# A change to a kernel

A Trainium2 kernel in raw Bass. Each change is traced through the code before it is run; then its result is given, and at the end why.

## The inputs

From the reference program:

~~~python
kernel_name = 'mk_gnn_preln_d2_gnn_r8_2e2e8d'
~~~

The reference program's inputs, by name, type and shape:

~~~text
x: float32 [6250, 160]
src: int32 [200000]
dst: int32 [200000]
edge_attr_3: float32 [200000, 3]
edge_attr_4: float32 [200000, 4]
edge_attr_64: float32 [200000, 64]
node_vec1: float32 [6250, 1]
L0_gnn_W_skip0: float32 [64, 96]
L0_gnn_W_skip1: float32 [32, 32]
L0_gnn_W_nl0: float32 [64, 64]
L0_gnn_W_nl1: float32 [32, 32]
L0_gnn_W_fc1: float32 [64, 64]
L0_gnn_W_fc2: float32 [64, 224]
L0_gnn_W_out_s: float32 [96, 96]
L0_gnn_W_out_v: float32 [128, 32]
L1_gnn_lin1_ws: float32 [64, 64]
L1_gnn_lin1_wv: float32 [32, 32]
L1_gnn_fc_w1: float32 [64, 64]
L1_gnn_fc_w2: float32 [64, 224]
L1_gnn_sc_ws: float32 [64, 96]
L1_gnn_sc_wv: float32 [32, 32]
L1_gnn_lin2_ws: float32 [96, 96]
L1_gnn_lin2_wv: float32 [128, 32]
~~~

## The kernel

This version passes the check below. Parts that the changes do not touch are left out, as marked.

~~~python
import numpy as np
import concourse.bass as bass
from concourse import mybir
from contextlib import ExitStack
FP32 = mybir.dt.float32
INT32 = mybir.dt.int32
ALU = mybir.AluOpType
ACT = mybir.ActivationFunctionType
AX = mybir.AxisListType
P = 125
NODES = 6250
EDGES = 200000
S_CH, V_CH = 64, 32
CH = S_CH + 3 * V_CH
NT = NODES // P
NB = 5
STEPS = NT // NB
G = 8
GROUPS = EDGES // (P * G)
HID = 64
WCOLS = 224
MSG = 96 + 3 * 128
OUT = 96 + 3 * V_CH
FEATS = 352
ROW = 256
SUMS = 2 * 97
X_ROUNDS = ((4, 5), (6, 7), (0, 1), (2, 3))
NEAR = 64
ACCS = 4
ACC_ROWS = NODES + 2 * P
LANES = 128
WINDOW = 128
ZERO_PARTS = 6
ZERO_COLS = ACC_ROWS * OUT // 128 // ZERO_PARTS
PAST_COLS = (ACC_ROWS - NODES) * OUT // 128
MAPS = CH + OUT
MAPS_A = MAPS - 2 * V_CH
BANK = 512
W_SS, W_VV, W_SV, W_DOT, W_CROSS = 0, 64, 96, 160, 192
def bc(ap, axis, n):
    ap = ap.unsqueeze(axis)
    shape = list(ap.shape)
    shape[axis] = n
    return ap.to_broadcast(shape)
def due(n, least=1):
    return not isinstance(n, int) or n >= least
def loop(engine, first, end, body, peel=1):
    for i in range(first, first + peel):
        body(i)
    with engine.Fori(first + peel, end) as i:
        body(i)
def exists(i):
    return not isinstance(i, int) or i >= 0
class Phase:
    pass
def allocate(nc, ctx):
    k = Phase()
    def sb(name, shape, dt=FP32):
        return ctx.enter_context(nc.sbuf_tensor(name, shape, dt))
    k.zero = sb("zero", [128, ZERO_COLS])
    k.zeroed = [ctx.enter_context(nc.semaphore(f"zeroed{l}")) for l in (0, 1)]
# ... lines 62 to 67 left out
    k.iota_row = sb("iota_row", [128, WINDOW])
# ... lines 69 to 82 left out
    k.banks = [ctx.enter_context(nc.psum_tensor(f"bank{n}", [128, BANK], FP32)) for n in range(8)]
    k.table = [nc.dram_tensor(f"table{l}", [NODES, CH], FP32).ap() for l in (0, 1)]
    k.x1 = nc.dram_tensor("x1", [P, NT * CH], FP32).ap()
    k.spans = nc.dram_tensor("spans", [GROUPS // 2, 8], FP32).ap()
    k.rhat = nc.dram_tensor("rhat", [P, GROUPS * G * 3], FP32).ap()
    k.acc = [[nc.dram_tensor(f"acc{l}_{n}", [ACC_ROWS, OUT], FP32).ap() for n in range(ACCS)]
             for l in (0, 1)]
    return k
def zero_part(engine, k, layer, n, m):
    view = k.acc[layer][n].rearrange("r c -> (r c)").rearrange("(p f) -> p f", p=128)
    engine.dma_start(view[:, m * ZERO_COLS:(m + 1) * ZERO_COLS], k.zero[:, :]).then_inc(k.zeroed[layer], 16)
def zero_past_nodes(engine, k, layer):
    rows = k.acc[layer][0][NODES:ACC_ROWS, :].rearrange("r c -> (r c)").rearrange("(p f) -> p f", p=128)
    engine.dma_start(rows, k.zero[:, 0:PAST_COLS]).then_inc(k.zeroed[layer], 16)
ZEROINGS = (ACCS - 1) * ZERO_PARTS + 1
def setup_phase(nc, k, w, ea3, attr, dst_col):
    ctx = ExitStack()
    with ctx:
        def sb(name, shape, dt=FP32):
            return ctx.enter_context(nc.sbuf_tensor(name, shape, dt))
        def sem(name):
            return ctx.enter_context(nc.semaphore(name))
        CHUNKS = 4
        EC = GROUPS * G // CHUNKS
# ... lines 107 to 111 left out
        PART = GROUPS // 2
# ... lines 113 to 136 left out
            sem("last"))
# ... lines 138 to 201 left out
        def _(act):
            for c in range(CHUNKS):
                act.wait_ge(s_sum, c + 1)
                if c:
                    act.wait_ge(s_unit, c)
                nc.scalar.activation(nrm[:, :], ss[:, :], ACT.Sqrt).then_inc(s_norm, 1)
        @block.tensor
        def _(pe):
            pe.wait_ge(s_mask, 5)
            pe.wait_ge(s_ends_p, 8)
            for c in range(8):
                nc.tensor.transpose(k.banks[c][0:PART, 0:P], ends_p[:, c, :], k.ident[0:P, 0:P]).then_inc(s_ends_ps, 1)
        @block.vector
        def _(dve):
# ... lines 216 to 251 left out
            def parts(x):
                return x.rearrange("p (e g) -> p e g", e=4)
            def near_parts(x):
                return x.rearrange("p (e g h) -> p e g h", e=4, h=2)
# ... lines 256 to 282 left out
            nc.vector.scalar_tensor_tensor(fits[:, :], widest[:, :], float(WINDOW), near_fits[:, :], ALU.is_lt,
                                           ALU.mult).then_inc(s_last, 1)
            dve.wait_ge(s_last, 6)
            nc.vector.scalar_tensor_tensor(k.narrow[:, :], least_step[:, :], 0.0, fits[:, :], ALU.is_ge, ALU.mult)
# ... lines 287 to 307 left out
def node_phase(nc, k, phase, x_in, x_out):
    combine, project = phase > 0, phase < 2
    ctx = ExitStack()
    with ctx:
        def sb(name, shape, dt=FP32):
            return ctx.enter_context(nc.sbuf_tensor(f"nodes{phase}_{name}", shape, dt))
        def sem(name):
            return ctx.enter_context(nc.semaphore(f"n{phase}_{name}"))
# ... lines 316 to 339 left out
        last = phase - 1
# ... lines 341 to 344 left out
        def upto(n, name):
            return n * len(order) + (order.index(name) + 1)
        PRE = "scaled" if phase == 2 else "pre"
        IN_USED = "x1" if combine else "cent"
        block = ctx.enter_context(nc.Block())
        def choose(engine, program):
            if phase < 2:
                program(ACCS if combine else 0)
                return
            narrow = engine.value_load(k.narrow[0:1, 0:1], min_val=0, max_val=1)
            with engine.If(narrow):
                program(2)
            with engine.Else():
                program(ACCS)
        @block.sync
        def _(sp):
            def program(copies):
                def load(n, b):
                    sp.dma_start(x[b][:, :, :].rearrange("p t c -> p (t c)"),
                                 x_in[:, bass.ds(n * (NB * CH), NB * CH)]).then_inc(in_dma[b], 16)
                    for a in range(copies):
                        sums = k.acc[last][a][0:NODES, :].rearrange("(p t) c -> p (t c)", p=P)
                        sp.dma_start(acc[b][:, a, :, :].rearrange("p t c -> p (t c)"),
                                     sums[:, bass.ds(n * (NB * OUT), NB * OUT)]).then_inc(in_dma[b], 16)
# ... lines 369 to 376 left out
        def _(dve):
            def program(copies):
                def both(i):
                    for b in (0, 1):
# ... lines 381 to 383 left out
                        if combine:
                            A, pre = acc[b], acc[b][:, 0, :, :]
                            if copies == 4:
                                nc.vector.tensor_tensor(A[:, 0:2, :, :].rearrange("p a t c -> p (a t c)"),
                                                        A[:, 0:2, :, :].rearrange("p a t c -> p (a t c)"),
                                                        A[:, 2:4, :, :].rearrange("p a t c -> p (a t c)"),
                                                        ALU.add).then_inc(dve_done, 1)
                                dve.wait_ge(dve_done, upto(n, "pairs"))
                            nc.vector.tensor_tensor(pre, pre, A[:, 1, :, :], ALU.add
                                                    ).then_inc(dve_done, 1 if copies == 4 else 2)
                            dve.wait_ge(dve_done, upto(n, "pre"))
                            if phase == 2:
                                nc.vector.tensor_tensor(
                                    pre, pre, bc(k.attr_c[:, bass.ds(n * NB, NB)], 2, OUT),
                                    ALU.mult).then_inc(dve_done, 1)
                            dve.wait_ge(gated, n + 1)
                            nc.vector.tensor_tensor(y[:, :, 0:S_CH], pre[:, :, 0:S_CH], gate[:, :, 0:S_CH],
                                                    ALU.mult).then_inc(dve_done, 1)
                            for c in range(3):
                                lo = S_CH + V_CH * c
                                ins = nc.vector.tensor_tensor(
                                    y[:, :, lo:lo + V_CH], pre[:, :, 96 + V_CH * c:96 + V_CH * (c + 1)],
                                    gate[:, :, S_CH:96], ALU.mult)
                            ins.then_inc(dve_done, 1)
                            dve.wait_ge(dve_done, upto(n, "vectors"))
                            if due(n):
                                dve.wait_ge(x1_stored, n * 16)
                            nc.vector.tensor_tensor(x1[:, :, :], x[b][:, :, :], y[:, :, :],
                                                    ALU.add).then_inc(dve_done, 1)
                            dve.wait_ge(dve_done, upto(n, "x1"))
                        if project:
                            nc.vector.tensor_reduce(sum_x[:, :], src[:, :, :], AX.X, ALU.add).then_inc(dve_done, 1)
                            dve.wait_ge(dve_done, upto(n, "sum_x"))
                            nc.vector.tensor_scalar(mean[:, :], sum_x[:, :], 1.0 / CH, None,
                                                    ALU.mult).then_inc(dve_done, 1)
                            dve.wait_ge(dve_done, upto(n, "mean"))
                            nc.vector.tensor_tensor(cent[:, :, :], src[:, :, :], bc(mean[:, :], 2, CH),
                                                    ALU.subtract).then_inc(dve_done, 1)
                            dve.wait_ge(dve_done, upto(n, "cent"))
                            nc.vector.tensor_tensor(square[:, :, :], cent[:, :, :], cent[:, :, :],
                                                    ALU.mult).then_inc(dve_done, 1)
                            dve.wait_ge(dve_done, upto(n, "square"))
                            nc.vector.tensor_reduce(sum_sq[:, :], square[:, :, :], AX.X, ALU.add).then_inc(dve_done, 1)
                            dve.wait_ge(dve_done, upto(n, "sum_sq"))
                            nc.vector.tensor_scalar(var[:, :], sum_sq[:, :], 1.0 / CH, 1e-5, ALU.mult,
                                                    ALU.add).then_inc(dve_done, 1)
                            dve.wait_ge(std_ready, n + 1)
                            nc.vector.reciprocal(rstd[:, :], std[:, :]).then_inc(dve_done, 1)
# ... lines 432 to 434 left out
                            nc.vector.scalar_tensor_tensor(h[:, :, :], cent[:, :, :], 0.0, bc(rstd[:, :], 2, CH),
                                                           ALU.max, ALU.mult).then_inc(dve_done, 1)
                loop(dve, 0, STEPS // 2, both)
            choose(dve, program)
        @block.scalar
        def _(act):
            def transposed_out(n):
                act.wait_ge(transposed, n + 1)
                for to, of, rows in ((hT_a, 0, 128), (hT_b, 2, V_CH)):
                    nc.scalar.activation(
                        to[:, 0:4, :].rearrange("r t p -> r (t p)"),
                        k.banks[of][0:rows, 0:4 * P], ACT.Copy).then_inc(hT_ready, 1)
                nc.scalar.activation(hT_a[:, 4, :], k.banks[1][:, 0:P], ACT.Copy).then_inc(hT_ready, 1)
                nc.scalar.activation(hT_b[:, 4, :], k.banks[1][0:V_CH, P:2 * P],
                                     ACT.Copy).then_inc(hT_ready, 1)
            def maps_out(n):
# ... lines 451 to 472 left out
                rows = k.table[phase].rearrange("(p t) c -> p t c", p=P)
                act.dma_start(rows[:, bass.ds(n * NB, NB), :], maps[:, :, 0:CH]).then_inc(table_stored, 16)
                rows = k.acc[phase][0][0:NODES, :].rearrange("(p t) c -> p t c", p=P)
                act.dma_start(rows[:, bass.ds(n * NB, NB), :], maps[:, :, CH:MAPS]).then_inc(skip_stored, 16)
            def both(i):
                for b in (0, 1):
# ... lines 479 to 503 left out
        if project:
            @block.tensor
            def _(pe):
                def step(n):
# ... lines 508 to 510 left out
                    for t in range(NB):
# ... lines 512 to 514 left out
                        ins = nc.tensor.transpose(k.banks[bank][0:V_CH, col:col + P], h[:, t, 128:CH],
                                                  k.ident[0:P, 0:P])
                    ins.then_inc(transposed, 1)
                    pe.wait_ge(hT_ready, (n + 1) * 4)
                    if due(n):
# ... lines 520 to 526 left out
def edge_phase(nc, k, layer, ef, idx, idx_rows, keycol, keys, vec, e0=None):
    ctx = ExitStack()
    with ctx:
        def sb(name, shape, dt=FP32):
            return ctx.enter_context(nc.sbuf_tensor(f"e{layer}_{name}", shape, dt))
        def two(name, shape, dt=FP32):
            return [sb(f"{name}{b}", shape, dt) for b in (0, 1)]
        def sem(name):
            return ctx.enter_context(nc.semaphore(f"e{layer}_{name}"))
        def sems(name, n=2):
            return [sem(f"{name}{m}") for m in range(n)]
# ... lines 538 to 541 left out
        vec_in = two("vec", [P, G, 3])
        hid = two("hid", [128, 4 * P])
        wts = two("wts", [P, G, WCOLS])
        xg = two("xg", [LANES, G, CH])
        msg = two("msg", [P, G, MSG])
        same_in = two("same", [P, G, WINDOW])
# ... lines 548 to 551 left out
        qs = two("q", [P, G, S_CH])
        y = sb("y", [P, G, 3, V_CH])
        d = sb("d", [P, G, 3, V_CH])
        dd = sb("dd", [P, G, V_CH])
        cross = sb("cross", [P, G, 6, V_CH])
# ... lines 557 to 575 left out
        relative = sb("relative", [P, G])
# ... lines 577 to 583 left out
        messages = sems("messages")
        w_psum, w_ready = sems("w_psum"), sems("w_ready")
        slotted, finished, keys_used = sem("slotted"), sem("finished"), sem("keys_used")
        turned_psum, turned_ready = sem("turned_psum"), sem("turned_ready")
# ... lines 588 to 599 left out
        q_ready, spread = slotted, finished
        if layer == 1:
            e0_in = sem("e0_in")
        level, side_level = sem("level"), sem("side_level")
        LAST = GROUPS // 2 - 1
        block = ctx.enter_context(nc.Block())
        def choose(engine, program):
            narrow = engine.value_load(k.narrow[0:1, 0:1], min_val=0, max_val=1)
            with engine.If(narrow):
                program(layer == 0, layer == 1)
            with engine.Else():
                program(False, False)
        def nth(i, b, q):
            return i * 4 + (2 * b + q // 2)
        def pair(i, b, q):
            return i * 8 + (4 * b + q)
        def rounds(i, b, r):
            return (i * 2 + b) * len(X_ROUNDS) + r
        def before(i, b):
            return (i, 0) if b else (i - 1, 1)
        @block.sync
        def _(sp):
            def program(x_window, windowed):
                def load_early(i, b):
                    g = i * 2 + b
                    if not x_window:
                        if due(i):
                            sp.wait_ge(gathered[b], i * (16 * G))
                        sp.dma_start(idx_in[b][0:P, :], idx[:, bass.ds(g * G, G)]).then_inc(indexed[b], 16)
                    if due(i):
                        sp.wait_ge(hid_psum[b], i)
                    sp.dma_start(ef_in[b][:, :], ef[bass.ds(g * 128, 128), :]).then_inc(features[b], 16)
                def load_vectors(i, b):
                    g = i * 2 + b
                    if windowed:
                        if due(i):
                            sp.wait_ge(messages[b], i)
                        sp.dma_start(key_in[b][:, :], keycol[:, bass.ds(g * G, G)]).then_inc(keyed[b], 16)
                        if due(i):
                            sp.wait_ge(spread, i * 2 + (b - 1))
                    else:
                        first = isinstance(i, int) and (i, b) == (1, 0)
                        if due(i):
                            sp.wait_ge(keys_used, 1 if first else i * 2 + (b - 2))
                    sp.dma_start(vec_in[b][:, :, :].rearrange("p g a -> p (g a)"),
                                 vec[:, bass.ds(g * (G * 3), G * 3)]).then_inc(loaded[b], 16)
                def load_keys(i, b):
                    g, b = i * 2 + (b - 1), 1 - b
                    col = keycol[:, bass.ds(g * G, G)]
                    row = keys[bass.ds(g, 1), :].to_broadcast([LANES, G * P])
                    if due(g, 2):
                        sp.wait_ge(keys_used, g - 1)
                    sp.dma_start(keyrow[b][:, :, :].rearrange("p g e -> p (g e)"), row).then_inc(keyed[b], 16)
                    sp.dma_start(key_in[b][:, :], col).then_inc(keyed[b], 16)
                def load_rows(i, b):
                    if due(i):
                        sp.wait_ge(hot_ready, i * 2 + (b - 1))
                    for h in (0, 1):
                        lo = h * (G // 2 * P)
                        sp.dma_start(row_of[b][h * NEAR:(h + 1) * NEAR, :],
                                     idx_rows[bass.ds(i * 2 + b, 1), lo:lo + G // 2 * P]
                                     .to_broadcast([NEAR, G // 2 * P])).then_inc(rows_in[b], 16)
                def load_window(i, b):
                    if due(i):
                        sp.wait_ge(x_psum, (i * 2 + (b - 1)) * len(X_ROUNDS))
                        sp.sem_inc(went_on, 1)
                    for h in (0, 1):
                        first = sp.value_load(k.near_i[0:1, bass.ds(i * 2 + b, 1), h:h + 1]
                                              .rearrange("p g h -> p (g h)"), min_val=0, max_val=NODES - NEAR)
                        sp.dma_start(xw[b][h * NEAR:(h + 1) * NEAR, :],
                                     k.table[layer][bass.ds(first, NEAR), :]).then_inc(window_in[b], 16)
                def store_window(i, b):
                    sp.wait_ge(sums_ready, i * 2 + (b + 1))
                    sp.sem_inc(went_on, 1)
                    if b:
                        sp.wait_ge(win_added[0], (i + 1) * 16)
                    elif due(i):
                        sp.wait_ge(win_added[1], i * 16)
                    sp.sem_inc(went_on, 1)
                    first = sp.value_load(k.base_i[0:1, bass.ds(i * 2 + b, 1)], min_val=0, max_val=NODES - 1)
                    sp.dma_start(k.acc[layer][1][bass.ds(first, WINDOW), :],
                                 win_outs[b][:, :]).then_inc(win_added[b], 16)
# ... lines 682 to 719 left out
                if layer == 0:
                    sp.wait_ge(k.zeroed[1], 16 * (ZERO_PARTS + 1 if x_window else ZEROINGS))
            choose(sp, program)
        @block.gpsimd
        def _(pool):
            def program(x_window, windowed):
                def gather(i, b, j):
                    pool.indirect_dma_start(xg[b][:, j, :], None, k.table[layer],
                                            bass.IndirectOffsetOnAxis(ap=idx_in[b][:, j:j + 1], axis=0)
                                            ).then_inc(gathered[b], 16)
                def before_gathers(i, b):
                    pool.wait_ge(indexed[b], (i + 1) * 16)
                    if due(i):
                        pool.wait_ge(messages[b], i)
                    pool.sem_inc(passed, 1)
                def scatter(i, b, j):
                    if isinstance(i, int) and i + b + j == 0:
                        if layer == 0:
                            pool.wait_ge(k.zeroed[0], 16 * ZEROINGS)
                        pool.wait_ge(lanes_set, 1)
                    if j == 0:
                        pool.wait_ge(slotted, i * 2 + (b + 1))
                    if j >= ACCS:
                        pool.wait_ge(added[b][j - ACCS], (i + 1) * 16)
                    elif b:
                        pool.wait_ge(added[0][j + G - ACCS], (i + 1) * 16)
                    else:
                        if due(i):
                            pool.wait_ge(added[1][j + G - ACCS], i * 16)
                    pool.sem_inc(passed, 1)
                    pool.indirect_dma_start(k.acc[layer][j % ACCS],
                                            bass.IndirectOffsetOnAxis(ap=slot[b][:, j:j + 1], axis=0),
                                            outs[b][:, j, :], None, compute_op=ALU.add).then_inc(added[b][j], 16)
                def gathers_alone(i):
                    for b in (0, 1):
                        before_gathers(i, b)
                        for j in range(G):
                            gather(i, b, j)
                def scatters_alone(i):
                    for b in (0, 1):
                        for j in range(G):
                            scatter(i, b, j)
                def both(i):
                    for b in (0, 1):
                        before_gathers(i, b)
                        for j in range(G):
                            gather(i, b, j)
                            if exists(i - 2):
                                scatter(i - 2, b, j)
# ... lines 769 to 777 left out
                for b in (0, 1):
                    for j in range(G):
                        pool.wait_ge(added[b][j], (LAST + 1) * 16)
            choose(pool, program)
        @block.tensor
        def _(pe):
            def program(x_window, windowed):
                def fc1_of(i, b):
                    pe.wait_ge(features[b], (i + 1) * 16)
                    if due(i) or b:
                        pe.wait_ge(hid_ready[1 - b], i + b)
                    nc.tensor.matmul(hid_ps[:, 0:4 * P], fc1[:, :], ef_in[b][:, :], start=True,
                                     stop=True).then_inc(hid_psum[b], 1)
                def weights_of(i, b, q, j, t):
                    half, cols = 64 * (t // 4), (t % 4) * P
                    return nc.tensor.matmul(w_ps[q % 2][0:P, j * WCOLS:(j + 1) * WCOLS],
                                            hid[b][half:half + 64, cols:cols + P], fc2[half:half + 64, :],
                                            start=True, stop=True)
                def x_of(b, m, t):
                    half, cols = NEAR * (t // 4), (t % 4) * P
                    return nc.tensor.matmul(x_ps[0:P, m * CH:(m + 1) * CH],
                                            hot[b][half:half + NEAR, cols:cols + P],
                                            xw[b][half:half + NEAR, :], start=True, stop=True)
                def weights(i, b, q):
                    if q % 2:
                        return
                    if q == 0:
                        pe.wait_ge(hid_ready[b], i + 1)
                    if due(i) or b or q:
                        pe.wait_ge(w_ready[0], nth(i, b, q))
                        pe.wait_ge(w_ready[1], nth(i, b, q))
                    for j in (0, 1):
                        lower = weights_of(i, b, 0, j, q + j)
                        upper = weights_of(i, b, 1, j, G // 2 + q + j)
                    lower.then_inc(w_psum[0], 1)
                    upper.then_inc(w_psum[1], 1)
# ... lines 814 to 816 left out
                        pe.wait_ge(window_in[b], (i + 1) * 32)
                        pe.wait_ge(hot_ready, i * 2 + (b + 1))
                    if due(i) or b or q > 1:
                        pe.wait_ge(w_ready[q % 2], nth(i, b, q))
                    if due(i) or b or q:
                        pe.wait_ge(x_ready, rounds(i, b, q))
                    for j, t in enumerate(X_ROUNDS[q]):
                        w = weights_of(i, b, q, j, 2 * q + j)
                        x = x_of(b, j, t)
                    w.then_inc(w_psum[q % 2], 1)
                    x.then_inc(x_psum, 1)
                def turn(i, b, q):
                    if q == 0:
                        pe.wait_ge(messages[b], i + 1)
                    if due(i) or b or q:
                        pe.wait_ge(turned_ready, pair(i, b, q) * 2)
                    for j in (0, 1):
                        for c, (lo, size) in enumerate(((0, 96), (96, 128), (224, 128))):
                            ins = nc.tensor.transpose(turned_ps[j][0:size, c * P:(c + 1) * P],
                                                      msg[b][:, 2 * q + j, lo:lo + size], k.ident[0:P, 0:P])
                        ins.then_inc(turned_psum, 1)
                def map_pair(i, b, q):
                    pe.wait_ge(turned_ready, pair(i, b, q) * 2 + 2)
                    if due(i) or b or q:
                        pe.wait_ge(mapped_ready, pair(i, b, q))
                    for j in (0, 1):
                        to = mapped_ps[0:P, j * ROW:(j + 1) * ROW]
                        nc.tensor.matmul(to[:, 0:96], turned[j][0:96, 0, :], out_s[:, :], start=True, stop=True)
                        nc.tensor.matmul(to[:, 96:160], turned[j][:, 1, :], k.map_q[layer][:, :],
                                         start=True, stop=True)
                        ins = nc.tensor.matmul(to[:, 160:224], turned[j][:, 2, :], k.map_yz[layer][:, :],
                                               start=True, stop=True)
                    ins.then_inc(mapped_psum, 1)
                def sum_pair(i, b, q):
                    if q == 0:
                        pe.wait_ge(finished, i * 2 + (b + 1))
                    if due(i) or b or q:
                        pe.wait_ge(sums_ready, pair(i, b, q))
                    for j in (0, 1):
                        row = mapped[b][:, 2 * q + j, :].rearrange("p (h c) -> p h c", h=2)[:, :, 0:97]
                        ins = nc.tensor.matmul(sums_ps[0:P, j * SUMS:(j + 1) * SUMS], same[b][:, 2 * q + j, :],
                                               row, start=True, stop=True)
                    ins.then_inc(sums_psum, 1)
                def agg_window(i, b, j):
                    if j == 0:
                        pe.wait_ge(messages[b], i + 1)
                        pe.wait_ge(spread, i * 2 + (b + 1))
                        if due(i):
                            pe.wait_ge(win_agg[b], i)
                    ins = nc.tensor.matmul(agg_ps[b][:, 0:MSG], same_in[b][:, j, :], msg[b][:, j, :],
                                           start=j == 0, stop=j == G - 1)
                    if j == G - 1:
                        ins.then_inc(summed[b], 1)
                def transposes(i, b):
                    pe.wait_ge(win_agg[b], i + 1)
                    if due(i) or b:
                        pe.wait_ge(turned_ready, i * 2 + b)
                    for c in range(4):
                        lo = 0 if c == 0 else 96 + 128 * (c - 1)
                        ins = nc.tensor.transpose(win_T_ps[:, c * WINDOW:(c + 1) * WINDOW],
                                                  agg_sb[b][:, lo:lo + 128], k.ident[:, :])
                    ins.then_inc(turned_psum, 1)
                def map_window(i, b):
                    pe.wait_ge(turned_ready, i * 2 + (b + 1))
# ... lines 881 to 889 left out
                    for c in range(3):
                        lo = 96 + V_CH * c
                        ins = nc.tensor.matmul(win_out_ps[:, lo:lo + V_CH], winT[b][:, 1 + c, :], out_v[:, :],
                                               start=False, stop=c == 2)
                    ins.then_inc(sums_psum, 1)
                def windows(i, b, next_weights):
                    last = before(i, b)
                    for j in range(G):
                        agg_window(i, b, j)
                        if j % 2:
                            next_weights(j // 2)
                        if j == 2 and exists(last[0]):
                            transposes(*last)
                        if j == 5 and exists(last[0]):
                            map_window(*last)
# ... lines 905 to 918 left out
                def ahead(i, b, q):
                    if x_window:
                        weights_and_x(i, b, q)
                    else:
                        weights(i, b, q)
# ... lines 924 to 927 left out
                def slot(i, b, ahead_too=True):
                    def next_hidden():
                        if ahead_too:
                            fc1_of(i + 1, b)
                    def next_weights(q):
                        if ahead_too:
                            ahead(i + 1, b, q)
                    if windowed:
                        next_hidden()
                        windows(i, b, next_weights)
                    else:
                        pairs(i, b, next_hidden, next_weights)
                def both(i):
                    for b in (0, 1):
                        slot(i, b)
# ... lines 943 to 954 left out
        def _(act):
            def program(x_window, windowed):
                def hidden(i, b):
                    act.wait_ge(hid_psum[b], i + 1)
                    if layer == 0:
                        nc.scalar.activation(hid[b][:, :], hid_ps[:, 0:4 * P], ACT.Relu).then_inc(hid_ready[b], 1)
                    else:
                        nc.scalar.activation(hid[b][:, :], hid_ps[:, 0:4 * P], ACT.Silu,
                                             scale=HID ** -0.5).then_inc(hid_ready[b], 1)
                def weights(i, b, q):
                    if q == 0:
                        if due(i):
                            act.wait_ge(messages[b], i)
                    act.wait_ge(w_psum[q % 2], nth(i, b, q) + 1)
                    first = 2 * q if x_window else G // 2 * (q % 2) + 2 * (q // 2)
                    to = wts[b][:, first:first + 2, :]
                    of = w_ps[q % 2][0:P, 0:2 * WCOLS].rearrange("p (j w) -> p j w", j=2)
                    if layer == 1:
                        for j in (0, 1):
                            nc.scalar.activation(to[:, j, 0:W_SV], of[:, j, 0:W_SV], ACT.Copy,
                                                 scale=e0_all[:, bass.ds((i * 2 + b) * G + (first + j), 1)])
                        to, of = to[:, :, W_SV:WCOLS], of[:, :, W_SV:WCOLS]
                    nc.scalar.activation(to, of, ACT.Copy).then_inc(w_ready[q % 2], 1)
                def spread_q(i, b, tiles):
                    if 0 in tiles:
                        act.wait_ge(q_ready, i * 2 + (b + 1))
                    for j in tiles:
                        for c in range(3):
                            lo = 96 + 128 * c
                            ins = nc.scalar.activation(msg[b][:, j, lo:lo + S_CH], qs[b][:, j, :], ACT.Copy,
                                                       scale=vec_in[b][:, j, c:c + 1])
                    if G - 1 in tiles:
                        ins.then_inc(spread, 1)
                def x_out(i, b, r):
                    tiles = X_ROUNDS[r]
                    act.wait_ge(x_psum, rounds(i, b, r) + 1)
                    nc.scalar.activation(xg[b][0:P, tiles[0]:tiles[-1] + 1, :].rearrange("p j c -> p (j c)"),
                                         x_ps[0:P, 0:len(tiles) * CH], ACT.Copy).then_inc(x_ready, 1)
                def turned_out(i, b, q):
                    if due(i) or b or q:
                        act.wait_ge(mapped_psum, pair(i, b, q))
                    for j in (0, 1):
                        act.wait_ge(turned_psum, pair(i, b, q) * 2 + (j + 1))
                        nc.scalar.activation(turned[j][0:96, 0, :], turned_ps[j][0:96, 0:P], ACT.Copy)
                        nc.scalar.activation(turned[j][:, 1:3, :].rearrange("c m e -> c (m e)"),
                                             turned_ps[j][:, P:3 * P], ACT.Copy).then_inc(turned_ready, 1)
                def mapped_out(i, b, q):
                    if due(i):
                        act.wait_ge(sums_psum, pair(i - 1, b, q) + 1)
                    act.wait_ge(mapped_psum, pair(i, b, q) + 1)
                    nc.scalar.activation(
                        mapped[b][:, 2 * q:2 * q + 2, 0:224],
                        mapped_ps[0:P, :].rearrange("p (j c) -> p j c", j=2)[:, :, 0:224],
                        ACT.Copy).then_inc(mapped_ready, 1)
                def sums_out(i, b, q):
                    if due(i):
                        act.wait_ge(added[b][2 * q], i * 16)
                    if due(i):
                        act.wait_ge(added[b][2 * q + 1], i * 16)
                    act.wait_ge(sums_psum, pair(i, b, q) + 1)
                    sums = sums_ps[0:P, 0:2 * SUMS].rearrange("p (j h c) -> p j h c", j=2, h=2)
                    nc.scalar.activation(mass[b][:, 2 * q:2 * q + 2], sums[:, :, 1, 96], ACT.Copy)
                    nc.scalar.activation(outs[b][0:P, 2 * q:2 * q + 2, :].rearrange("p j (h c) -> p j h c", h=2),
                                         sums[:, :, :, 0:96], ACT.Copy).then_inc(sums_ready, 1)
                def window_steps(i, b):
                    def window_out():
                        act.wait_ge(summed[b], i + 1)
                        nc.scalar.activation(agg_sb[b][:, :], agg_ps[b][:, 0:MSG], ACT.Copy).then_inc(win_agg[b], 1)
                    def transposed_out():
                        act.wait_ge(turned_psum, i * 2 + (b + 1))
                        nc.scalar.activation(winT[b][:, :, :].rearrange("c m e -> c (m e)"), win_T_ps[:, :],
                                             ACT.Copy).then_inc(turned_ready, 1)
                    def rows_out():
                        act.wait_ge(sums_psum, i * 2 + (b + 1))
                        if due(i):
                            act.wait_ge(win_added[b], i * 16)
                        nc.scalar.activation(win_outs[b][:, :], win_out_ps[:, 0:OUT],
                                             ACT.Copy).then_inc(sums_ready, 1)
                    return window_out, transposed_out, rows_out
                def windows(i, b, next_weights, next_spread=True):
                    last = before(i, b)
                    after = (i + 1, 0) if b else (i, 1)
                    moves = window_steps(*last) if exists(last[0]) else ()
                    for q in range(4):
                        if q in (0, 1, 3) and moves:
                            moves[(0, 1, None, 2)[q]]()
                        next_weights(q)
                        if q < 3 and next_spread:
                            spread_q(*after, range(G)[3 * q:3 * q + 3])
# ... lines 1044 to 1057 left out
                def ahead(i, b, q):
                    weights(i, b, q)
                    if x_window:
                        x_out(i, b, q)
# ... lines 1062 to 1069 left out
                def slot(i, b, ahead_too=True):
                    def next_hidden():
                        if ahead_too:
                            hidden(i + 1, b)
                    def next_weights(q):
                        if ahead_too:
                            ahead(i + 1, b, q)
                    if windowed:
                        next_hidden()
                        windows(i, b, next_weights, next_spread=ahead_too or b == 0)
                    else:
                        pairs(i, b, next_hidden, next_weights)
                def both(i):
                    for b in (0, 1):
                        slot(i, b)
# ... lines 1085 to 1096 left out
        def _(dve):
            def program(x_window, windowed):
                tt = nc.vector.tensor_tensor
                def hot_of(i, b):
                    dve.wait_ge(rows_in[b], (i + 1) * 32)
                    if due(i):
                        dve.wait_ge(x_psum, (i * 2 + (b - 1)) * len(X_ROUNDS))
                    nc.vector.tensor_scalar(hot[b][:, :], row_of[b][:, :],
                                            k.near_rows[:, bass.ds(i * 2 + b, 1)], None,
                                            ALU.is_equal).then_inc(hot_ready, 1)
                def moved_of(i, b):
                    if due(i):
                        dve.wait_ge(sums_psum, i * 2 + (b - 1))
                    nc.vector.tensor_scalar(moved_in[b][:, :], k.iota_row[:, :],
                                            k.moved[:, bass.ds(i * 2 + b, 1)], None,
                                            ALU.is_equal).then_inc(moved_ready, 1)
                def products(i, b, last):
                    n = i * 2 + b
                    def reached(l):
                        dve.wait_ge(level, n * 3 + l)
                    W, X, M, e = wts[b], xg[b][0:P, :, :], msg[b], vec_in[b]
                    V = X[:, :, S_CH:CH].rearrange("p g (c m) -> p g c m", c=3)
                    if windowed:
                        MV = M[:, :, 96:MSG].rearrange("p g (c m) -> p g c m", c=3)[:, :, :, S_CH:128]
                    else:
                        MV = M[:, :, 160:FEATS].rearrange("p g (c m) -> p g c m", c=3)
                    dve.wait_ge(loaded[b], (i + 1) * 16)
                    for bank in (0, 1):
                        dve.wait_ge(w_ready[bank], nth(i, b, 2) + 1)
                    if x_window:
                        dve.wait_ge(x_ready, (i * 2 + (b + 1)) * len(X_ROUNDS))
                    else:
                        dve.wait_ge(gathered[b], (i + 1) * (16 * G))
                    if windowed:
                        if due(i):
                            dve.wait_ge(summed[b], i)
                        dve.wait_ge(keyed[b], (i + 1) * 16)
                        nc.vector.tensor_scalar(relative[:, :], key_in[b][:, :], k.base[0:P, bass.ds(n, 1)],
                                                None, ALU.subtract)
                        tt(qs[b][:, :, :], W[:, :, W_SV:W_DOT], X[:, :, 0:S_CH], ALU.mult).then_inc(q_ready, 1)
                    else:
                        if due(i):
                            dve.wait_ge(turned_psum, i * 16 + (8 * b - 8))
                        tt(M[:, :, 96:160], W[:, :, W_SV:W_DOT], X[:, :, 0:S_CH], ALU.mult)
                    tt(d[:, :, :, :], V, bc(e[:, :, :], 3, V_CH), ALU.mult)
                    tt(y[:, :, :, :], V, bc(W[:, :, W_CROSS:WCOLS], 2, 3), ALU.mult)
                    tt(M[:, :, 0:S_CH], W[:, :, W_SS:W_VV], X[:, :, 0:S_CH], ALU.mult)
                    tt(MV[:, :, :, 0:32], V, bc(W[:, :, W_VV:W_SV], 2, 3), ALU.mult).then_inc(level, 1)
                    if x_window and not last:
                        hot_of(i + 1, b)
                    reached(1)
                    tt(cross[:, :, 2:5:2, :], bc(y[:, :, 0, :], 2, 2), bc(e[:, :, 1:3], 3, V_CH), ALU.mult)
                    tt(cross[:, :, 1:4:2, :], bc(y[:, :, 2, :], 2, 2), bc(e[:, :, 0:2], 3, V_CH), ALU.mult)
                    tt(cross[:, :, 0, :], y[:, :, 1, :], bc(e[:, :, 2], 2, V_CH), ALU.mult)
                    tt(cross[:, :, 5, :], y[:, :, 1, :], bc(e[:, :, 0], 2, V_CH), ALU.mult)
                    ins = tt(dd[:, :, :], d[:, :, 0, :], d[:, :, 1, :], ALU.add)
                    ins.then_inc(level, 1)
                    if windowed:
                        tt(same_in[b][:, :, :], bc(k.iota_row[0:P, :], 1, G), bc(relative[:, :], 2, WINDOW),
                           ALU.is_equal)
                    reached(2)
                    tt(dd[:, :, :], dd[:, :, :], d[:, :, 2, :], ALU.add).then_inc(level, 1)
                    tt(MV[:, :, :, 32:64], cross[:, :, 0:3, :], cross[:, :, 3:6, :], ALU.subtract)
                    reached(3)
                    tt(M[:, :, 64:96], dd[:, :, :], W[:, :, W_DOT:W_CROSS], ALU.mult).then_inc(messages[b], 1)
                def finish(i, b):
                    dve.wait_ge(mapped_ready, pair(i, b, 4))
                    part = mapped[b][:, :, 96:128]
                    vectors = mapped[b][:, :, 128:224].rearrange("p g (c m) -> p g c m", c=3)
                    tt(by_e[:, :, :, :], bc(part, 2, 3), bc(kept[b][:, :, :], 3, V_CH),
                       ALU.mult).then_inc(side_level, 1)
                    dve.wait_ge(side_level, max(1, 2 * (i * 2 + b)) if isinstance(i, int) else i * 4 + 2 * b)
                    tt(vectors, vectors, by_e[:, :, :, :], ALU.add).then_inc(finished, 1)
                def same_keys(i, b):
                    keys_c = key_in[b][:, :]
                    dve.wait_ge(keyed[b], (i + 1) * 32)
                    if due(i):
                        dve.wait_ge(sums_psum, pair(i - 1, b, 4))
                    tt(same[b][:, :, :], keyrow[b][0:P, :, :], bc(keys_c, 2, P), ALU.is_equal)
                    nc.vector.tensor_scalar(away[b][:, :], keys_c, -1.0, k.trash[0:P, 0:1],
                                            ALU.mult, ALU.add).then_inc(keys_used, 1)
                def slots(i, b):
                    dve.wait_ge(sums_ready, pair(i, b, 4))
                    dve.wait_ge(keys_used, i * 2 + (b + 1))
                    nc.vector.scalar_tensor_tensor(move[b][:, :], mass[b][:, :], k.limit[:, 0:1], away[b][:, :],
                                                   ALU.is_lt, ALU.mult).then_inc(side_level, 1)
                    last = isinstance(i, int) and (i, b) == (LAST, 1)
                    dve.wait_ge(side_level, i * 4 + (2 * b + (2 if last else 3)))
                    nc.vector.tensor_scalar(slot[b][0:P, :], move[b][:, :], -1.0, k.trash[0:P, 0:1],
                                            ALU.mult, ALU.add).then_inc(slotted, 1)
                def both(i, last=False):
                    for b in (0, 1):
# ... lines 1189 to 1209 left out
                ins = nc.vector.memset(win_outs[1][:, :], 0.0)
                ins.then_inc(lanes_set, 1)
                if x_window:
                    hot_of(0, 0)
# ... lines 1214 to 1226 left out
_WEIGHTS = {
# ... lines 1228 to 1234 left out
def build(nc, t, out):
    ctx = ExitStack()
    with ctx:
        k = allocate(nc, ctx)
        w = {l: {name: t[full] for name, full in _WEIGHTS[l].items()} for l in (0, 1)}
        setup_phase(nc, k, w, t["ea3"], t["attr"], t["dst_col"])
        node_phase(nc, k, 0, t["x"], None)
        edge_phase(nc, k, 0, t["ef"], t["dst_col"], t["dst_row"], t["src_col"], t["src_row"], k.rhat)
        node_phase(nc, k, 1, t["x"], k.x1)
        edge_phase(nc, k, 1, t["ef"], t["src_col"], t["src_row"], t["dst_col"], t["dst_row"], t["e1"], t["e0"])
        node_phase(nc, k, 2, k.x1, out)
def kernel(**inputs):
# ... lines 1247 to 1249 left out
    def by_component(x):
        v = x[:, S_CH:].reshape(-1, V_CH, 3).transpose(0, 2, 1).reshape(-1, 3 * V_CH)
        return np.concatenate([x[:, :S_CH], v], 1)
    def by_tile(e):
        return e.reshape(GROUPS, G, P, -1).transpose(2, 0, 1, 3)
# ... lines 1255 to 1270 left out
    aps = {name: nc.dram_tensor(f"in_{name}", v.shape, mybir.dt.from_np(v.dtype), kind="ExternalInput").ap()
           for name, v in host.items()}
    out = nc.dram_tensor("out", [P, NT * CH], FP32, kind="ExternalOutput").ap()
# ... lines 1274 to 1279 left out
~~~

## The check

Each version is built for the chip and then run in the instruction-level simulator with its race detector on. The run must end, and the outputs must be finite and agree with the reference within bounds. A version can fail by a data race, a semaphore race, a deadlock, NaN or inf, wrong values, a read of memory that it has not written, or a refusal by the build. The simulator fills memory that was never written with NaN and refuses most reads of bytes that still belong to an earlier tile. The race detector takes semaphore waits and drains, with what follows from them, as order. Queue order serves between TensorE's matmuls and transposes, except in the row-tile case below; on another engine it does not order a compute instruction's write after an earlier compute instruction's read, whatever the distance. It also counts as data races, when nothing orders them, two engines on one PSUM bank and 32-partition quadrant, reads included; two matmuls from different row tiles of one tiling mode into one bank and quadrant; and two Pool instructions in which different Q7 cores both read or both write the same 16 partitions, the cores being counted from each operand's start partition. A wait on an engine's compute instruction covers its earlier compute instructions. Most reads of SBUF or PSUM bytes last written under another tensor's name are refused, padding included.

## Change 1, to the kernel above

~~~diff
--- before.py
+++ after.py
@@ -633,7 +633,7 @@
                     g = i * 2 + b
                     if windowed:
                         if due(i):
-                            sp.wait_ge(messages[b], i)
+                            sp.wait_ge(messages[b], i * 2)
                         sp.dma_start(key_in[b][:, :], keycol[:, bass.ds(g * G, G)]).then_inc(keyed[b], 16)
                         if due(i):
                             sp.wait_ge(spread, i * 2 + (b - 1))
@@ -730,7 +730,7 @@
                 def before_gathers(i, b):
                     pool.wait_ge(indexed[b], (i + 1) * 16)
                     if due(i):
-                        pool.wait_ge(messages[b], i)
+                        pool.wait_ge(messages[b], i * 2)
                     pool.sem_inc(passed, 1)
                 def scatter(i, b, j):
                     if isinstance(i, int) and i + b + j == 0:
@@ -826,8 +826,8 @@
                     w.then_inc(w_psum[q % 2], 1)
                     x.then_inc(x_psum, 1)
                 def turn(i, b, q):
-                    if q == 0:
-                        pe.wait_ge(messages[b], i + 1)
+                    if q % 2 == 0:
+                        pe.wait_ge(messages[b], i * 2 + (q // 2 + 1))
                     if due(i) or b or q:
                         pe.wait_ge(turned_ready, pair(i, b, q) * 2)
                     for j in (0, 1):
@@ -859,7 +859,7 @@
                     ins.then_inc(sums_psum, 1)
                 def agg_window(i, b, j):
                     if j == 0:
-                        pe.wait_ge(messages[b], i + 1)
+                        pe.wait_ge(messages[b], i * 2 + 2)
                         pe.wait_ge(spread, i * 2 + (b + 1))
                         if due(i):
                             pe.wait_ge(win_agg[b], i)
@@ -964,7 +964,7 @@
                 def weights(i, b, q):
                     if q == 0:
                         if due(i):
-                            act.wait_ge(messages[b], i)
+                            act.wait_ge(messages[b], i * 2)
                     act.wait_ge(w_psum[q % 2], nth(i, b, q) + 1)
                     first = 2 * q if x_window else G // 2 * (q % 2) + 2 * (q // 2)
                     to = wts[b][:, first:first + 2, :]
@@ -1112,14 +1112,6 @@
                                             ALU.is_equal).then_inc(moved_ready, 1)
                 def products(i, b, last):
                     n = i * 2 + b
-                    def reached(l):
-                        dve.wait_ge(level, n * 3 + l)
-                    W, X, M, e = wts[b], xg[b][0:P, :, :], msg[b], vec_in[b]
-                    V = X[:, :, S_CH:CH].rearrange("p g (c m) -> p g c m", c=3)
-                    if windowed:
-                        MV = M[:, :, 96:MSG].rearrange("p g (c m) -> p g c m", c=3)[:, :, :, S_CH:128]
-                    else:
-                        MV = M[:, :, 160:FEATS].rearrange("p g (c m) -> p g c m", c=3)
                     dve.wait_ge(loaded[b], (i + 1) * 16)
                     for bank in (0, 1):
                         dve.wait_ge(w_ready[bank], nth(i, b, 2) + 1)
@@ -1133,32 +1125,45 @@
                         dve.wait_ge(keyed[b], (i + 1) * 16)
                         nc.vector.tensor_scalar(relative[:, :], key_in[b][:, :], k.base[0:P, bass.ds(n, 1)],
                                                 None, ALU.subtract)
-                        tt(qs[b][:, :, :], W[:, :, W_SV:W_DOT], X[:, :, 0:S_CH], ALU.mult).then_inc(q_ready, 1)
+                        tt(qs[b][:, :, :], wts[b][:, :, W_SV:W_DOT], xg[b][0:P, :, 0:S_CH],
+                           ALU.mult).then_inc(q_ready, 1)
+                    elif due(i):
+                        dve.wait_ge(turned_psum, i * 16 + (8 * b - 8))
+                    for half in (0, 1):
+                        half_products(i, b, half)
+                        if half == 0 and x_window and not last:
+                            hot_of(i + 1, b)
+                def half_products(i, b, half):
+                    n = i * 2 + b
+                    tiles = slice(G // 2 * half, G // 2 * (half + 1))
+                    def reached(l):
+                        dve.wait_ge(level, n * 6 + (3 * half + l))
+                    W, X, M, e = wts[b][:, tiles, :], xg[b][0:P, tiles, :], msg[b][:, tiles, :], vec_in[b][:, tiles, :]
+                    D, Y, C, DD = d[:, tiles, :, :], y[:, tiles, :, :], cross[:, tiles, :, :], dd[:, tiles, :]
+                    V = X[:, :, S_CH:CH].rearrange("p g (c m) -> p g c m", c=3)
+                    if windowed:
+                        MV = M[:, :, 96:MSG].rearrange("p g (c m) -> p g c m", c=3)[:, :, :, S_CH:128]
                     else:
-                        if due(i):
-                            dve.wait_ge(turned_psum, i * 16 + (8 * b - 8))
+                        MV = M[:, :, 160:FEATS].rearrange("p g (c m) -> p g c m", c=3)
                         tt(M[:, :, 96:160], W[:, :, W_SV:W_DOT], X[:, :, 0:S_CH], ALU.mult)
-                    tt(d[:, :, :, :], V, bc(e[:, :, :], 3, V_CH), ALU.mult)
-                    tt(y[:, :, :, :], V, bc(W[:, :, W_CROSS:WCOLS], 2, 3), ALU.mult)
+                    tt(D, V, bc(e, 3, V_CH), ALU.mult)
+                    tt(Y, V, bc(W[:, :, W_CROSS:WCOLS], 2, 3), ALU.mult)
                     tt(M[:, :, 0:S_CH], W[:, :, W_SS:W_VV], X[:, :, 0:S_CH], ALU.mult)
                     tt(MV[:, :, :, 0:32], V, bc(W[:, :, W_VV:W_SV], 2, 3), ALU.mult).then_inc(level, 1)
-                    if x_window and not last:
-                        hot_of(i + 1, b)
                     reached(1)
-                    tt(cross[:, :, 2:5:2, :], bc(y[:, :, 0, :], 2, 2), bc(e[:, :, 1:3], 3, V_CH), ALU.mult)
-                    tt(cross[:, :, 1:4:2, :], bc(y[:, :, 2, :], 2, 2), bc(e[:, :, 0:2], 3, V_CH), ALU.mult)
-                    tt(cross[:, :, 0, :], y[:, :, 1, :], bc(e[:, :, 2], 2, V_CH), ALU.mult)
-                    tt(cross[:, :, 5, :], y[:, :, 1, :], bc(e[:, :, 0], 2, V_CH), ALU.mult)
-                    ins = tt(dd[:, :, :], d[:, :, 0, :], d[:, :, 1, :], ALU.add)
-                    ins.then_inc(level, 1)
                     if windowed:
-                        tt(same_in[b][:, :, :], bc(k.iota_row[0:P, :], 1, G), bc(relative[:, :], 2, WINDOW),
-                           ALU.is_equal)
+                        tt(same_in[b][:, tiles, :], bc(k.iota_row[0:P, :], 1, G // 2),
+                           bc(relative[:, tiles], 2, WINDOW), ALU.is_equal)
+                    tt(C[:, :, 2:5:2, :], bc(Y[:, :, 0, :], 2, 2), bc(e[:, :, 1:3], 3, V_CH), ALU.mult)
+                    tt(C[:, :, 1:4:2, :], bc(Y[:, :, 2, :], 2, 2), bc(e[:, :, 0:2], 3, V_CH), ALU.mult)
+                    tt(C[:, :, 0, :], Y[:, :, 1, :], bc(e[:, :, 2], 2, V_CH), ALU.mult)
+                    tt(C[:, :, 5, :], Y[:, :, 1, :], bc(e[:, :, 0], 2, V_CH), ALU.mult)
+                    tt(DD, D[:, :, 0, :], D[:, :, 1, :], ALU.add).then_inc(level, 1)
                     reached(2)
-                    tt(dd[:, :, :], dd[:, :, :], d[:, :, 2, :], ALU.add).then_inc(level, 1)
-                    tt(MV[:, :, :, 32:64], cross[:, :, 0:3, :], cross[:, :, 3:6, :], ALU.subtract)
+                    tt(DD, DD, D[:, :, 2, :], ALU.add).then_inc(level, 1)
+                    tt(MV[:, :, :, 32:64], C[:, :, 0:3, :], C[:, :, 3:6, :], ALU.subtract)
                     reached(3)
-                    tt(M[:, :, 64:96], dd[:, :, :], W[:, :, W_DOT:W_CROSS], ALU.mult).then_inc(messages[b], 1)
+                    tt(M[:, :, 64:96], DD, W[:, :, W_DOT:W_CROSS], ALU.mult).then_inc(messages[b], 1)
                 def finish(i, b):
                     dve.wait_ge(mapped_ready, pair(i, b, 4))
                     part = mapped[b][:, :, 96:128]
~~~

### Trace

1. Hunks in order.
   - `load_vectors` (sync): the `messages[b]` threshold goes from i to i*2.
   - `before_gathers` (gpsimd): the same alteration.
   - `turn` (tensor): it waits on `messages[b]` at q 0 and 2, at i*2 + (q//2 + 1).
   - `agg_window`: the threshold becomes i*2 + 2.
   - `weights` on scalar: i*2.
   - `products` (vector): the local views move out, the `turned_psum` wait moves into an `elif`, and `hot_of` goes between two calls of the new `half_products`.
   - `half_products`: tiles 0-3, then 4-7, of `d`, `y`, `cross`, `dd`, `msg` and `same_in`. `level` rises by 3 per half and `messages[b]` by 1 per half. `same_in` is written before the crosses.

2. Does every `messages[b]` threshold match two increments per step? The only printed increment is `ALU.mult).then_inc(messages[b], 1)` on the last multiply of each half, so after the products of (i, b) the value is 2(i+1).
   - Sync, pool and scalar at step i want all of step i-1: 2i. For i=1 that is 2; for i=99 it is 198. `due(i)` skips i=0.
   - `agg_window` wants both halves of i: 2 at i=0, 200 at i=99.
   - Every increment comes from the vector engine, in one sequence, so no two unordered increments can meet a wait. The printed thresholds agree. Any use in left-out lines cannot be judged.

3. Does `turn` at q=0 or 1 read tiles of the second half? It reads `msg[b][:, 2 * q + j, lo:lo + size]`: q=0 gives tiles 0, 1; q=1 gives 2, 3; q=2 gives 4, 5; q=3 gives 6, 7. At i=0 the waits are 1 and 2; at i=50 they are 101 and 102. Half 0 writes tiles 0-3 in columns 0:64, 64:96, 96:160 and 160:352 (`FEATS`), which is the whole of the slices 0:96, 96:224 and 224:352. The multiply carrying the increment is the half's last instruction, and its completion covers the earlier ones. While half 1 is being written, tensor reads other bytes of `msg[b]`. Both `turn` calls without a wait of their own follow a waiting one on the same engine.

4. `level` arithmetic. `reached(l)` waits n*6 + 3*half + l. Each half increments on the MV multiply, the first DD add and the second DD add.
   - n=0, half 0: waits 1, 2, 3. Half 1: waits 4, 5, 6.
   - n=1 starts at 7; n=199, half 1 ends at 1200.
   Each awaited increment precedes its wait in the stream, so the engine cannot block on itself.

5. Which read-after-write pairs need those waits? The Trainium skill states that program order alone leaves a same-engine vector read-after-write unsafe, so each is listed.
   - `C` and `DD` read `Y` and `D`: after `reached(1)`, whose increment follows both writes.
   - The second `DD` reads the first, and the subtract reads `C`: after `reached(2)`, incremented after all four `C` writes.
   - The last multiply reads the second `DD`: after `reached(3)`.
   - `same_in` reads `relative`, written before `qs`: `reached(1)` of half 0 covers it.

6. Write-after-read across products, since vector queue order does not count.
   - `relative` is rewritten by the next products. Its last reader, the half-1 `same_in`, precedes the DD increment awaited by `reached(2)`. Moving it ahead of the crosses therefore tightens the order.
   - `D` is last read by the second add, awaited by `reached(3)`; `Y` by the crosses, awaited by `reached(2)`.
   - `C` is read by the subtract, after the level-3 increment, and `DD` by the last multiply. Both are next written for the same tiles in the next products, after its `reached(1)` for that half, whose awaited increment is on a later instruction and covers both.
   - Between the two halves of one products all four buffers use disjoint tiles.

7. Were any waits lost with the removed block? `turned_psum` at i*16 + (8*b - 8) stays, for non-windowed runs with `due(i)`, before any `msg` write. For n=2 it is 8, the eight transposing increments of n=0. `summed[b]`, `keyed[b]`, `loaded[b]`, `w_ready` and `x_ready` or `gathered` all remain ahead of the halves. `same_in` and `qs` are rewritten after `summed[b]`, as earlier.

8. Could `hot_of` between the halves close a cycle? It runs when `x_window` holds, which `program(layer == 0, layer == 1)` pairs with windowed false.
   - `hot_of(i+1, b)` waits for `x_psum` at (n+1)*4. Products n already waited for `x_ready` at (n+1)*4, and each `x_out` needs the matching `x_psum`, so it is met.
   - It also waits `rows_in[b]`; `load_rows(i+1, b)` waits `hot_ready` n+1, reached by earlier products.
   - Half 1 therefore needs nothing that follows the tensor engine's wait for message 2i+2. Scalar's `weights(i+1, b, 0)` waits for both halves, and half 1 itself waits only on `level`. Tensor work held by a full `w_ps` bank is released when it completes.
   The order inside `pairs` and `weights_and_x` is partly left out, but no edge from the second half back to tensor exists in the printed code.

9. Does the earlier message let any engine reuse memory too soon? `wts[b]` and `xg[b]` are overwritten under i*2, that is, both halves of the preceding use of b. `x_out` follows that wait in scalar's stream through `ahead`, so round (4, 5) coming first does no harm. `vec_in[b]`: windowed, the message wait precedes it; otherwise the `keys_used` wait is unchanged and each products call remains one block ahead of what follows it. The order of `same_keys` in `both` is left out.

10. Operand shapes. `V`, `D` and `Y` are [125, 4, 3, 32]; `bc(e, 3, V_CH)` gives the same; `bc(W[..., 192:224], 2, 3)` gives the same. `C[:, :, 2:5:2, :]` is [125, 4, 2, 32], matched by both broadcasts. `bc(k.iota_row[0:P, :], 1, 4)` and `bc(relative[:, tiles], 2, 128)` are both [125, 4, 128]. All are fp32 in SBUF from partition 0, with ranks as before. `half_products` is defined after `products` in the same scope, so the name resolves when called. No buffer is added.

11. Weighing. No fault was found in the printed lines. The riskiest new access is the transpose of tiles 0-3 of `msg[b]` while half 1 is written; `pe.wait_ge(messages[b], i * 2 + (q // 2 + 1))` closes it, since q // 2 names exactly the half holding those tiles. What remains is an unprinted use of `messages` or `level`. The forecast is a pass.

Verdict before the run: it passes the check (chance of passing: 87 in 100).

### Result

The version passed the check. It also gave the right result on a Trainium2 chip.

## Why change 1 passed

A near version failed with a data race:

~~~text
RaceCondition: Single-core race (core 0)
READ(e1_relative) without proper synchronization with prior op WRITE(e1_relative) which is DVE instruction #7133, but this READ is only synchronized with DVE instructions through #7132.
Prior Instruction I-11441 : DVE TensorScalarPtr wait:S[e1_keyed0]>=16 out=[dt.float32@e1_relative_set:[[8, 125], [1, 8]]] in=[dt.int32@e1_key0_set:[[8, 125], [1, 8]], dt.float32@base_set:[[200, 125], [1, 1]]] op0=AluOpType.subtract reverse0=False op1=AluOpType.bypass reverse1=False apply_transpose=False is_tensor_scalar_addr=False is_scalar_tensor_tensor=False is_tensor_tensor_scan=False negate_second_output=False 
[cut]
~~~

From that version to this one:

~~~diff
--- before.py
+++ after.py
@@ -1151,8 +1151,8 @@
                     tt(M[:, :, 0:S_CH], W[:, :, W_SS:W_VV], X[:, :, 0:S_CH], ALU.mult)
                     tt(MV[:, :, :, 0:32], V, bc(W[:, :, W_VV:W_SV], 2, 3), ALU.mult).then_inc(level, 1)
+                    reached(1)
                     if windowed:
                         tt(same_in[b][:, tiles, :], bc(k.iota_row[0:P, :], 1, G // 2),
                            bc(relative[:, tiles], 2, WINDOW), ALU.is_equal)
-                    reached(1)
                     tt(C[:, :, 2:5:2, :], bc(Y[:, :, 0, :], 2, 2), bc(e[:, :, 1:3], 3, V_CH), ALU.mult)
                     tt(C[:, :, 1:4:2, :], bc(Y[:, :, 2, :], 2, 2), bc(e[:, :, 0:2], 3, V_CH), ALU.mult)
~~~

The most fragile place is `relative`. `products` writes it in the windowed layer without an increment of its own, and the half-0 `same_in` comparison soon reads it on the same engine. The change moves that comparison from behind the crosses to just after `reached(1)`.

`reached(1)` stands before the comparison. For half 0 it waits `level` at n*6 + 1. The increment it waits for sits on the `MV` multiply, which comes after the `relative` write, and a wait on an engine's compute instruction covers its earlier compute instructions. That checker rule decides the case.

In the near version `reached(1)` stood after the comparison. The message reports a read of `e1_relative` against the `TensorScalarPtr` subtract, DVE instruction #7133, synchronized only through #7132. The subtract waits `e1_keyed0` at 16, so it belongs to the first block. The reader's line is cut. It is likely the half-0 comparison, because half 1 comes after half 0's `reached(3)`. `q_ready` does not help, since no printed vector line waits on it.

The Trainium skill likewise says the DRAIN does not make a same-engine read-after-write safe, but measured one intervening vector instruction as enough. Here `qs`, `D`, `Y`, `M` and `MV` intervene, so harm from the near version on a chip is unclear, and no chip run of it is shown.

The trace in hindsight. The forecast was right. Step 5 decided it: "`reached(1)` of half 0 covers it" names the exact wait whose position separates the two versions. Step 11 nevertheless ranked the transposes of `msg[b]` as riskiest.

Two steps are literally false in a detail. Step 3: "Both `turn` calls without a wait of their own"; q=1 and q=3 lack only the `messages` wait and still wait on `turned_ready`. Step 8: "reached by earlier products" does not hold at n=0 or n=1, where the awaited `hot_ready` of 1 or 2 comes from the `hot_of(0, 0)` or `hot_of(0, 1)` ahead of all products; its conclusion stands. The recounted thresholds hold: 101 and 102 at i=50, 198 and 200 at i=99, and `level` ending at 1200.

Steps 8 and 9 rested partly on left-out lines (`pairs`, `weights_and_x`, `both`), and step 2 left unprinted uses of `messages` open. The pass settles those doubts for the check; the correct chip run shows no harm in that run.

To carry over. When a vector instruction is moved earlier past a semaphore wait, list each operand written earlier on that engine and find a wait, still ahead of the moved read, on a compute instruction's increment at or after the write, or an explicit drain between the two. Include operands such as `relative` whose write carries no increment.
